# A change to a kernel

A Trainium2 kernel in Tile for eight cores. Each change is traced through the code before it is run; then its result is given, and at the end why.

## The inputs

From the reference program:

~~~python
kernel_name = 'mk_xattn_ffn_d2_seqx_r8_5a8808'
~~~

The reference program's inputs, by name, type and shape, before any split over the cores:

~~~text
x: bfloat16 [32, 128, 128]
ctx_1024: bfloat16 [32, 128, 128]
L0_xattn_W_q: bfloat16 [128, 128]
L0_xattn_W_k: bfloat16 [128, 128]
L0_xattn_W_v: bfloat16 [128, 128]
L0_xattn_W_o: bfloat16 [128, 128]
L0_ffn_norm_w: bfloat16 [128]
L0_ffn_wq: bfloat16 [128, 2048]
L0_ffn_keys: bfloat16 [8, 32, 2, 128]
L0_ffn_expert_down: bfloat16 [1024, 128]
L0_ffn_expert_up: bfloat16 [1024, 128]
L1_xattn_Wq: bfloat16 [128, 128]
L1_xattn_bq: bfloat16 [128]
L1_xattn_Wk: bfloat16 [128, 128]
L1_xattn_bk: bfloat16 [128]
L1_xattn_Wv: bfloat16 [128, 128]
L1_xattn_bv: bfloat16 [128]
L1_xattn_Wo: bfloat16 [128, 128]
L1_xattn_bo: bfloat16 [128]
L1_ffn_rhs: bfloat16 [128, 128]
~~~

## The kernel

This version passes the check below. Parts that the changes do not touch are left out, as marked.

~~~python
import numpy as np
from ml_dtypes import bfloat16
import concourse.tile as tile
from concourse import bass, mybir
DT = mybir.dt
BF, FP, HF = DT.bfloat16, DT.float32, DT.float16
ALU = mybir.AluOpType
AF = mybir.ActivationFunctionType
AX = mybir.AxisListType.X
PSUM = bass.MemoryType.PSUM
NB = 4
STRIDE = (1, 2, 4, 8)
NK = (128, 64, 32, 16)
KOFF = (0, 128, 192, 224)
POFF = (0, 0, 64, 96)
RS8 = 1.0 / float(np.sqrt(8.0))
MAGIC = 12582912.0
BLOCK = object()
class Op:
    __slots__ = ("eng", "name", "fn", "args", "kw")
    def __init__(self, eng, name, fn, args, kw):
        self.eng, self.name, self.fn, self.args, self.kw = eng, name, fn, args, kw
class Alt:
    __slots__ = ("ops",)
    def __init__(self, *ops):
        self.ops = ops
class Alloc:
    __slots__ = ("tag", "make", "uses")
    def __init__(self, tag, make, uses):
        self.tag, self.make, self.uses = tag, make, uses
class Ring:
    def __init__(self, pool, bufs):
        self.pool, self.bufs, self.live, self.freed, self.sch = pool, bufs, {}, set(), None
    def full(self, tag, n):
        q = self.live.get(tag, ())
        return len(q) >= n and q[0] not in self.freed
    def tile(self, shape, dt, tag, name, bufs=None):
        n = bufs or self.bufs
        t = self.pool.tile(shape, dt, tag=tag, name=name, bufs=n)
        q = self.live.setdefault(tag, [])
        if len(q) >= n:
            old = q.pop(0)
            self.sch.dead.add(old)
            self.sch.avail[t.name] = max([a[2] for a in self.sch.acc.get(old, ())], default=0) + 110
        q.append(t.name)
        return t
class Eng:
    def __init__(self, tag, real):
        self._tag, self._real = tag, real
    def __getattr__(self, name):
        fn = getattr(self._real, name)
        return lambda *a, **k: Op(self._tag, name, fn, a, k)
def _box(ap):
    dims = ap.ap
    ps = dims[0][0]
    p0, f0 = divmod(ap.offset, ps) if ps else (0, ap.offset)
    f1 = f0 + sum(st * (n - 1) for st, n in dims[1:])
    return p0, p0 + dims[0][1] - 1, f0, f1
def _cols(ap):
    n = 1
    for _, k in ap.ap[1:]:
        n *= k
    return n
class Streams:
    LAT = {
# ... lines 66 to 69 left out
    }
    def __init__(self, avail, slots):
        self.free = {"PE": 0, "ACT": 1500, "DVE": 200, "POOL": 200}
        self.acc = {}
        self.avail = avail
        self.slots = slots
        self.owner = {}
        self.cols = {}
        self.filler = None
        self.now = 0
        self.patience = 200
        self.dead = set()
    def aps(self, op):
        ws, rs = [], []
        first = True
        for k, a in list(enumerate(op.args)) + list(op.kw.items()):
            if hasattr(a, "dep_tracking_offset"):
                (ws if first else rs).append(a)
                first = False
        return ws, rs
    def clock(self, t):
        k = int(t // 3413)
        if self.cols.get(k - 1, 0) < 3060:
            return 0.834
        return 0.513 if self.cols.get(k - 2, 0) >= 3060 else 0.417
    def dur(self, op, w, rs, start):
        n = _cols(w) if w is not None else 1
        psum = any(r.tensor.name in self.owner for r in rs)
        fp = w is not None and w.dtype == FP
        src = rs[0] if rs else None
        if op.eng == "PE":
            c = self.clock(start)
            n = _cols(rs[1]) if op.name == "matmul" else 128
            f = 1.0
            if src.dtype == FP:
                f = 4.0 if op.name == "matmul" else 2.0
            if op.name == "matmul" and src.ap[0][1] == 32:
                f = 0.55
            return max(27, n * c * f)
        if op.name == "preload_act_table_set":
            return 1283
        nin = max([n] + [_cols(r) for r in rs[:2]])
        ptrs = sum(_cols(r) == 1 for r in rs[1:])
        if op.eng == "ACT":
            return nin * 0.833 + (145 if ptrs else 52) + (43 if n == 1 else 0)
        if op.eng == "POOL":
            if op.kw.get("op") == ALU.pow:
                return 505
            if op.name in ("memset", "tensor_copy"):
                return nin * 0.7 + 110
            if op.name == "tensor_scalar":
                return nin * (1.05 if src.dtype == BF else 1.75) + 120
            return nin * 1.95 + 110
        if op.name == "memset":
            return nin * 0.5 + 60
        if op.name in ("max", "match_replace"):
            return _cols(rs[-1]) * 1.04 + 69
        if op.name == "scalar_tensor_tensor":
            return nin * 1.042 + 69 + 60 * ptrs
        if op.name == "tensor_scalar":
            bf = w.dtype == BF and src.dtype == BF
            return nin * (1.042 if psum else 0.27 if bf else 0.55) + 65 + 60 * ptrs
        if op.name == "tensor_copy" and w.dtype == BF and src.dtype == BF:
            return nin * 0.52 + 66
        return nin * 1.042 + (150 if op.name == "reciprocal" and psum else 69)
    def ready(self, op):
        ws, rs = self.aps(op)
        t = 0
        for ap, wr in [(a, True) for a in ws] + [(a, False) for a in rs]:
            nm = ap.tensor.name
            b = _box(ap)
            t = max(t, self.avail.get(nm, 0))
            for ob, owr, end, eng in self.acc.get(nm, ()):
                if not (wr or owr):
                    continue
                if ob[1] < b[0] or b[1] < ob[0] or ob[3] < b[2] or b[3] < ob[2]:
                    continue
                if eng == op.eng:
                    lat = 0 if eng == "PE" else (130 if owr else 0)
                else:
                    lat = self.LAT[eng][op.eng]
                t = max(t, end + lat)
        return max(t, self.free[op.eng])
    def pick(self, req):
        if not isinstance(req, Alt):
            return self.ready(req), req
        best = None
        for op in req.ops:
            ws, rs = self.aps(op)
            t = self.ready(op)
            end = t + self.dur(op, ws[0], rs, t)
            if best is None or end < best[0]:
                best = (end, t, op)
        return best[1:]
    def done_at(self, tile):
        return max((a[2] for a in self.acc.get(tile.name, ()) if a[1]), default=0)
    def issue(self, op, start):
        if op.eng == "PE" and self.filler is not None:
            while True:
                t = self.free["PE"]
                fill, n = self.filler
                d = n * self.clock(t)
                if t + d + 40 > start:
                    break
                fill()
                self.free["PE"] = t + d
                k = int((t + d) // 3413)
                self.cols[k] = self.cols.get(k, 0) + n
        ws, rs = self.aps(op)
        end = start + self.dur(op, ws[0] if ws else None, rs, start)
        if op.eng == "PE":
            k = int(end // 3413)
            n = _cols(rs[1]) if op.name == "matmul" else 128
            n *= (4 if op.name == "matmul" else 2) if rs[0].dtype == FP else 1
            self.cols[k] = self.cols.get(k, 0) + n * rs[0].ap[0][1] / 128
        self.free[op.eng] = end
        self.now = max(self.now, start)
        for ap, wr in [(a, True) for a in ws] + [(a, False) for a in rs]:
            nm = ap.tensor.name
            assert nm not in self.dead, "tile %s was replaced" % nm
            lst = self.acc.setdefault(nm, [])
            b = _box(ap)
            lst.append((b, wr, end, op.eng))
            if len(lst) > 64:
                del lst[0:16]
            own = self.owner.get(nm)
            if own and op.eng != "PE":
                own[1] -= 1
                if own[1] == 0:
                    self.slots[own[0]].append((end + 100, own[2]))
        return op.fn(*op.args, **op.kw)
    def run(self, streams):
        live = [[pr, g, None, True, None, None] for pr, g in streams]
        while live:
            cands = []
            progress = False
            for st in list(live):
                if st[3]:
                    try:
                        st[2] = st[1].send(st[4])
                    except StopIteration:
                        live.remove(st)
                        progress = True
                        continue
                    st[4] = None
                    st[3] = False
                req = st[2]
                if req is BLOCK:
                    st[3] = True
                    continue
                if isinstance(req, Alloc):
                    free = [k for k in (req.tag if isinstance(req.tag, tuple) else (req.tag,)) if self.slots[k]]
                    if not free:
                        continue
                    pool = min(free, key=lambda k: self.slots[k][0][0])
                    t, tag = self.slots[pool].pop(0)
                    tile = req.make(tag)
                    self.owner[tile.name] = [pool, req.uses, tag]
                    self.avail[tile.name] = t
                    st[3], st[4], st[5] = True, tile, tile.name
                    progress = True
                    break
                t, req = self.pick(req)
                pr = st[0] if not callable(st[0]) else st[0](req.eng)
                own = self.owner.get(st[5])
                if 13.5 <= pr < 25 and own and own[1] > 0 and own[0] in ("l", "t"):
                    pr = 6 + pr / 100
                cands.append((t, pr, st, req.eng, req))
            else:
                if not cands:
                    if progress:
                        continue
                    assert not live, "streams are stuck"
                    return
                t, _, st, eng, op = min(cands, key=lambda c: c[0])
                ws, rs = self.aps(op)
                wait = max(self.patience, 0.5 * self.dur(op, ws[0] if ws else None, rs, t))
                t, _, st, eng, op = min((c for c in cands if c[3] == eng and c[0] <= t + wait), key=lambda c: c[1])
                st[4] = self.issue(op, t)
                st[3] = True
def input_shard_spec():
    return {
        "x": (("core_a", "core_b", "hbm"), None, None),
        "ctx_1024": (("core_a", "core_b", "hbm"), None, None),
    }
# ... lines 255 to 284 left out
def kernel(tc, ins, outs):
    nc = tc.nc
    out = outs[0]
    V, S, G, T = Eng("DVE", nc.vector), Eng("ACT", nc.scalar), Eng("POOL", nc.gpsimd), Eng("PE", nc.tensor)
# ... lines 289 to 292 left out
    with ExitStack() as ctx:
        cp = ctx.enter_context(tc.tile_pool(name="const", bufs=1))
        wk = Ring(ctx.enter_context(tc.tile_pool(name="work", bufs=4)), 4)
        psP = ctx.enter_context(tc.tile_pool(name="psP", bufs=1, space=PSUM))
        pa = ExitStack()
        psA = pa.enter_context(tc.tile_pool(name="psA", bufs=1, space=PSUM))
        def bank(tag, dt=FP, uses=1):
            def make(key):
                pool = pools["B"] if key in ("W", "l2", "S2") else psA if key in ("X", "t") else psP
                n = 1024 if key in PAIR else 512
                return pool.tile([128, n if dt == FP else 2 * n], dt, tag=key, name=key, bufs=1)
            return Alloc(tag, make, uses)
        pools = {}
        PAIR = ("S", "S2", "X")
        nc.scalar.preload_act_table_set("natural_log_exp_and_others")
        x_sb = cp.tile([128, NB, 128], BF, name="x_sb")
        c_sb = cp.tile([128, NB, 128], BF, name="c_sb")
        cf = cp.tile([128, cfn.shape[1]], FP, name="cf")
        cb = cp.tile([128, cbn.shape[1]], BF, name="cb")
        w0 = cp.tile([128, 4, 128], BF, name="w0")
        w1 = cp.tile([128, 5, 128], BF, name="w1")
        wq = cp.tile([128, 2048], BF, name="wq")
        ky = cp.tile([128, 2, 2, 128], BF, name="ky")
        ed = cp.tile([128, 8, 128], BF, name="ed")
        eu = cp.tile([128, 8, 128], BF, name="eu")
        vecs = cp.tile([128, 5], BF, name="vecs")
        bo_pad = cp.tile([128, 128], BF, name="bo_pad")
# ... lines 320 to 324 left out
        for k, n in enumerate(("W_k", "W_v", "W_o")):
            nc.sync.dma_start(out=w0[:, k + 1, :], in_=ins["L0_xattn_" + n][:, :])
        nc.sync.dma_start(out=cb[:, 128:], in_=cbd[:, 128:])
        nc.sync.dma_start(out=wq[:], in_=ins["L0_ffn_wq"][:, :])
        nc.sync.dma_start(
            out=ky[:],
            in_=ins["L0_ffn_keys"].rearrange("(c h) k p j -> (h k) c p j", c=2),
        )
        nc.sync.dma_start(out=ed[:], in_=ins["L0_ffn_expert_down"].rearrange("(n p) d -> p n d", p=128))
        nc.sync.dma_start(out=eu[:], in_=ins["L0_ffn_expert_up"].rearrange("(n p) d -> p n d", p=128))
        for k, n in enumerate(("xattn_Wq", "xattn_Wk", "xattn_Wv", "xattn_Wo", "ffn_rhs")):
            nc.sync.dma_start(out=w1[:, k, :], in_=ins["L1_" + n][:, :])
        for k, n in enumerate(("L0_ffn_norm_w", "L1_xattn_bq", "L1_xattn_bk", "L1_xattn_bv")):
            nc.gpsimd.dma_start(out=vecs[:, k:k + 1], in_=ins[n].rearrange("(p o) -> p o", o=1))
        nc.gpsimd.memset(bo_pad[:], 0.0)
        nc.gpsimd.dma_start(out=bo_pad[0:1, :], in_=ins["L1_xattn_bo"].rearrange("(o p) -> o p", o=1))
        idb = cb[:, 0:128]
        sel = cb[:, 128:1152]
        selA = cb[:, 1152:1664].rearrange("p (g k) -> p g k", g=4)
        selB = cb[:, 1664:2176].rearrange("p (g k) -> p g k", g=4)
        onesrow = cb[:, 2176:2304]
        tokb = cb[:, 2304:2320]
        idf = cf[:, 0:128]
        ropeC = cf[:, 128:136]
        ropeS = cf[:, 136:144]
        hmask = cf[:, 144:160]
        tokf = cf[:, 177:193]
        grpf = cf[:, 193:201]
        nropeC = cf[:, 160:168]
        nropeS = cf[:, 168:176]
        eps5 = cf[:, 176:177]
        done = set()
        def cpy(dst, src, bias=None):
            op = S.copy(dst, src) if bias is None else S.activation(dst, src, AF.Identity, bias=bias)
            if "k3" not in done:
                return op
            return Alt(op, V.tensor_copy(dst, src) if bias is None else V.tensor_scalar(dst, src, bias, None, op0=ALU.add))
        def ln_stats(src, tag):
            mv = wk.tile([128, NB, 2], FP, tag="mv" + tag, name="mv", bufs=1)
            for b in range(NB):
                st = wk.tile([128, 6], FP, tag="bnst", name="st", bufs=8)
                yield V.bn_stats(st[:], src[:, b, :])
                yield V.bn_aggr(mv[:, b, :], st[:])
            return mv
        def rsq(v, scale, eps, tag, bufs=4):
            r = wk.tile(list(v.shape), FP, tag="rs" + tag, name="r", bufs=bufs)
            if tag == "f":
                yield G.tensor_scalar(r[:], v, scale, eps, op0=ALU.mult, op1=ALU.add)
                yield G.tensor_tensor(r[:], r[:], mhalf[:], op=ALU.pow)
            else:
                yield S.activation(r[:], v, AF.Ln, bias=eps5, scale=scale)
                yield S.activation(r[:], r[:], AF.Exp, scale=-0.5)
            return r
        ones = cp.tile([128, 128], BF, name="ones")
        mhalf = cp.tile([128, 1], FP, name="mhalf")
        fill = cp.tile([128, 256], BF, name="fill")
        zero = cp.tile([128, 128], BF, name="zero")
        Kpad = cp.tile([128, NB, 16, 32], BF, name="Kpad")
        Qpad = cp.tile([128, NB, 16, 32], BF, name="Qpad")
        Vh = cp.tile([128, NB, 16, 9], HF, name="Vh")
        nw = cp.tile([128, 1], FP, name="nw")
        def fills():
            yield G.memset(mhalf[:], -0.5)
            yield V.memset(ones[:], 1.0)
            yield V.memset(fill[:], 0.5)
            yield G.memset(zero[:], 0.0)
            sch.free["PE"] = 700
            dm = psA.tile([128, 512], FP, tag="D", name="dm", bufs=1)
            sch.filler = (lambda: nc.tensor.matmul(dm[:, 0:256], ones[:], fill[:], start=True, stop=True)), 256
            for pad in (Qpad, Kpad):
                yield V.memset(pad[:].rearrange("p b h d -> p (b h) d")[:, :, 24:32], 0.0)
            yield V.memset(Kpad[:].rearrange("p b h d -> p (b h) d")[:, :, 24:25], 1.0)
            yield G.memset(Vh[:, :, :, 8:9], 1.0)
            done.add("fill")
        xT = cp.tile([128, NB, 128], BF, name="xT")
        ctxT = cp.tile([128, NB, 128], BF, name="ctxT")
        wqT = cp.tile([128, 1, 128], BF, name="wqT")
        wkvT = cp.tile([128, 2, 128], BF, name="wkvT")
        woT = cp.tile([128, 1, 128], FP, name="woT")
        cs = cp.tile([128, 128], FP, name="cs")
        stats0 = {}
        def tcopy(eng, dst, src, n, ident, tag):
            p = yield bank(tag, BF)
            for k in range(n):
                yield T.transpose(p[:, k * 128:(k + 1) * 128], src(k), ident)
            yield eng(dst, p[:, 0:n * 128].rearrange("p (n t) -> p n t", n=n))
        def start_x():
            yield from tcopy(S.copy, xT[:], lambda k: x_sb[:, k, :], NB, idb, "t")
            yield from tcopy(S.copy, ctxT[:], lambda k: c_sb[:, k, :], NB, idb, "X")
            yield from tcopy(S.copy, woT[:], lambda k: w0[:, 3, :], 1, idb, "l")
            done.add("x")
        def start_w():
            yield from tcopy(V.tensor_copy, wqT[:], lambda k: w0[:, 0, :], 1, idb, "l")
            p = yield bank("l")
            yield T.matmul(p[:, 0:128], ones[:], wqT[:, 0, :], start=True, stop=True)
            yield S.copy(cs[:], p[:, 0:128])
            yield from tcopy(V.tensor_copy, wkvT[:], lambda k: w0[:, 1 + k, :], 2, idb, "l")
            yield V.tensor_copy(nw[:], vecs[:, 0:1])
            done.add("w")
        def start_s():
            mv = yield from ln_stats(x_sb, "0")
            stats0["mv"] = mv
            stats0["r"] = yield from rsq(mv[:, :, 1], 1.0, 1e-5, "0", 1)
            done.add("s0")
        qbank = {}
        def qkv(b0, nb=1):
            n = 16 * nb
            mv0, r0 = stats0["mv"], stats0["r"]
            if b0 == 3:
                while 2 not in qbank:
                    yield BLOCK
                pa_ = qbank[2][:, 512:1024]
            else:
                pa_ = yield (bank("t", FP, 5), bank("l", FP, 5), bank("S", FP, 10))[b0]
                qbank[b0] = pa_
            pq, pk, pv = pa_[:, 0:128], pa_[:, 128:256], pa_[:, 256:384]
            for i in range(nb):
                yield T.matmul(pq[:, i * 128:(i + 1) * 128], xT[:, b0 + i, :], wqT[:, 0, :], start=True, stop=True)
            for i in range(nb):
                yield T.matmul(pk[:, i * 128:(i + 1) * 128], ctxT[:, b0 + i, :], wkvT[:, 0, :], start=True, stop=True)
            for i in range(nb):
                yield T.matmul(pv[:, i * 128:(i + 1) * 128], ctxT[:, b0 + i, :], wkvT[:, 1, :], start=True, stop=True)
            W_ = 128 * nb
            vh3 = Vh[:, b0:b0 + nb].rearrange("p b h d -> p (b h) d")[:, :, 0:8]
            pv3 = pv[:, 0:W_].rearrange("p (n d) -> p n d", d=8)
            yield S.copy(vh3, pv3)
            u1 = wk.tile([128, n, 8], FP, tag="t1k", name="u1", bufs=4)
            u2 = wk.tile([128, n, 4, 2], FP, tag="t2k", name="u2", bufs=4)
            yield V.tensor_tensor(u1[:], pk[:, 0:W_].rearrange("p (n d) -> p n d", d=8),
                            ropeC.unsqueeze(1).to_broadcast([128, n, 8]), op=ALU.mult)
            sw = pk[:, 0:W_].rearrange("p (n k two) -> p n k two", k=4, two=2)
            sS = ropeS.rearrange("p (k two) -> p k two", two=2)
            for a in (0, 1):
                yield V.tensor_tensor(u2[:, :, :, a], sw[:, :, :, 1 - a],
                                sS[:, :, a].unsqueeze(1).to_broadcast([128, n, 4]), op=ALU.mult)
            fk = wk.tile([128, n, 8], FP, tag="ropef", name="f", bufs=4)
            yield G.tensor_tensor(fk[:], u1[:], u2[:].rearrange("p n k two -> p n (k two)"), op=ALU.add)
            t1 = wk.tile([128, nb, 16, 8], FP, tag="t1q", name="t1", bufs=4)
            t2 = wk.tile([128, nb, 16, 4, 2], FP, tag="t2q", name="t2", bufs=4)
# ... lines 464 to 466 left out
            for i in range(nb):
                t = wk.tile([128, 16, 8], FP, tag="tq", name="t", bufs=4)
# ... lines 469 to 478 left out
            fq = wk.tile([128, n, 8], FP, tag="ropef", name="f", bufs=4)
# ... lines 480 to 488 left out
        x1 = cp.tile([128, NB, 128], FP, name="x1")
        STAG = ("X", "S", "X", "S")
        def attn0(b):
            tag = "l"
            ROWS = [slice(32 * j, 32 * j + 32) for j in range(4)]
            def tr(srcs, name):
                p = yield bank(tag, BF)
                for i, src in enumerate(srcs):
                    for g in range(4):
                        yield T.transpose(p[:, (4 * i + g) * 128:(4 * i + g + 1) * 128],
                                    src[:, b, 4 * g:4 * g + 4, :].rearrange("p h d -> p (h d)"), idb)
                n = 4 * len(srcs)
                dst = wk.tile([128, n, 128], BF, tag=name, name=name)
                yield S.copy(dst[:], p[:, 0:128 * n].rearrange("p (g t) -> p g t", g=n))
                return dst
            def scores(c, lhs, rhs):
                sc = yield bank(STAG[b])
                sc = sc[:].rearrange("p (a g k) -> p a g k", a=2, g=4)
                for g in range(4):
                    for a in (0, 1):
                        r = ROWS[2 * c + a]
                        yield T.matmul(sc[:, a, g, :], lhs[r, g, :], rhs[r, g, :], start=True, stop=True)
                return sc
            KQ = yield from tr((Kpad, Qpad), "KQ")
            KT, QT = KQ[:, 0:4, :], KQ[:, 4:8, :]
# ... lines 514 to 517 left out
            QM = yield from tr((Qpad,), "QM")
            done.add("h%d" % b)
            Ps = []
            for c in range(2):
                sc = yield from scores(c, KT, QM)
                P = wk.tile([128, 2, 4, 128], HF, tag="P0", name="P", bufs=8)
# ... lines 524 to 532 left out
            rin = wk.tile([128, 16], FP, tag="rin0", name="rin")
            yield V.reciprocal(rin[:], po3[:, :, 8])
            o = wk.tile([128, 16, 8], FP, tag="o", name="o")
# ... lines 536 to 538 left out
            oT = wk.tile([128, 128], FP, tag="oT", name="oT")
            yield S.copy(oT[:], p[:, 0:128])
            p2 = yield bank(tag, FP, 3)
            yield T.matmul(p2[:, 0:128], idb, x_sb[:, b, :], start=True, stop=False)
            yield T.matmul(p2[:, 0:128], oT[:], woT[:, 0, :], start=False, stop=True)
            st = wk.tile([128, 6], FP, tag="bnst", name="st", bufs=8)
            mv = wk.tile([128, 2], FP, tag="mvf", name="mv")
            yield V.bn_stats(st[:], p2[:, 0:128])
            yield S.copy(x1[:, b, :], p2[:, 0:128])
            yield V.bn_aggr(mv[:], st[:])
            r = yield from rsq(mv[:, 1:2], 1.0 + 1e-5, 1e-10, "f", 4)
            y = wk.tile([128, 128], FP, tag="y", name="y")
# ... lines 551 to 556 left out
        M = cp.tile([128, 512], FP, name="M")
        nidb = cp.tile([128, 128], BF, name="nidb")
        edT = cp.tile([128, 8, 128], BF, name="edT")
        def prep_m():
            kyT = cp.tile([128, 2, 2, 128], BF, name="kyT")
# ... lines 562 to 566 left out
            wT = cp.tile([128, 16, 128], BF, name="wT")
# ... lines 568 to 580 left out
        def prep_ed():
            p = yield bank("l", BF)
            for k in range(8):
                yield T.transpose(p[:, k * 128:(k + 1) * 128], ed[:, k, :], idb)
            yield S.copy(edT[:], p[:].rearrange("p (k d) -> p k d", k=8))
            done.add("E")
        wT1 = cp.tile([128, 4, 128], BF, name="wT1")
        Kbd = cp.tile([128, NB, 4, 256], BF, name="Kbd")
        VA = cp.tile([128, NB, 4, 9], BF, name="VA")
        VB = cp.tile([128, NB, 4, 27], BF, name="VB")
        qr = cp.tile([128, 128], BF, name="qr")
        rsb = cp.tile([128, 128], FP, name="rsb")
        def prep_l1():
# ... lines 594 to 600 left out
            KT1 = cp.tile([128, NB, 128], BF, name="KT1")
# ... lines 602 to 606 left out
            cTp = cp.tile([128, NB, 128], BF, name="cTp")
# ... lines 608 to 628 left out
            rT = cp.tile([128, 128], FP, name="rT")
            yield V.tensor_copy(rT[:], p[:, 0:128])
            am = cp.tile([128, 4], FP, name="am")
# ... lines 632 to 636 left out
            qT = cp.tile([128, 128], BF, name="qT")
# ... lines 638 to 645 left out
        x2 = cp.tile([128, NB, 128], FP, name="x2")
        x2p = []
        yT = cp.tile([128, NB, 128], FP, name="yT")
        ywT = cp.tile([128, NB, 128], BF, name="ywT")
        GT = cp.tile([128, NB, 8, 128], BF, name="GT")
        gdone = [0] * NB
        def ffn_h():
            while "E" not in done or not all("e%d" % b in done for b in range(NB)):
                yield BLOCK
            for b in range(NB):
# ... lines 656 to 669 left out
        def topk(b):
# ... lines 671 to 673 left out
            hl = wk.tile([128, 8, 2, 64], BF, tag="hl", name="hl", bufs=2)
            pm3 = pm[:].rearrange("p (h k) -> p h k", h=8)
            yield S.copy(hl[:, :, 0, :], pm3)
            yield T.matmul(pm3, nidb[:], hl[:, :, 0, :], start=False, stop=True, skip_group_check=True)
            yield S.copy(hl[:, :, 1, :], pm3)
            sim = wk.tile([128, 8, 64], FP, tag="sim", name="sim", bufs=2)
            yield G.tensor_tensor(sim[:], hl[:, :, 0, :], hl[:, :, 1, :], op=ALU.add)
            p = yield bank(tag, BF)
            for h in range(8):
                yield T.transpose(p[:, h * 128:(h + 1) * 128], hl[:, h].rearrange("p a k -> p (a k)"), idb)
            sT = wk.tile([128, 8, 8, 16], BF, tag="sT", name="sT")
            yield S.copy(sT[:].rearrange("p u h t -> p h u t"), p[:].rearrange("p (h u t) -> p h u t", h=8, u=8))
            simT[b] = sT
            done.add("t%d" % b)
            m8 = wk.tile([128, 8, 2, 8], FP, tag="m8", name="m8")
            rest = wk.tile([128, 8, 32], FP, tag="rest", name="rest", bufs=2)
            cand = wk.tile([128, 8, 91], FP, tag="cand", name="cand", bufs=2)
            for h in range(8):
                yield V.max(m8[:, h, 0, :], sim[:, h, 0:32])
            yield G.tensor_tensor(cand[:, :, 0:32], sim[:, :, 32:64], m8[:, :, 0, 0:1].to_broadcast([128, 8, 32]), op=ALU.add)
            for h in range(8):
                yield V.max(m8[:, h, 1, :], sim[:, h, 32:64])
            o = 64
            for i0, i1, nj in ((1, 2, 8), (2, 4, 5), (4, 5, 3), (5, 8, 2)):
                n = i1 - i0
                yield G.tensor_tensor(cand[:, :, o:o + n * nj].rearrange("p h (i j) -> p h i j", i=n),
                                m8[:, :, 0, i0:i1].unsqueeze(3).to_broadcast([128, 8, n, nj]),
                                m8[:, :, 1, 0:nj].unsqueeze(2).to_broadcast([128, 8, n, nj]), op=ALU.add)
                o += n * nj
            for h in range(8):
                yield V.match_replace(rest[:, h, :], m8[:, h, 0, :], sim[:, h, 0:32], -1e30)
            yield G.tensor_tensor(cand[:, :, 32:64], rest[:], m8[:, :, 1, 0:1].to_broadcast([128, 8, 32]), op=ALU.add)
            ca = wk.tile([128, 8, 8], FP, tag="ca", name="ca")
            cr = wk.tile([128, 8, 91], FP, tag="cr", name="cr", bufs=2)
            c2 = wk.tile([128, 8, 8], FP, tag="c2", name="c2")
            for h in range(8):
                yield V.max(ca[:, h, :], cand[:, h, :])
            for h in range(8):
                yield V.match_replace(cr[:, h, :], ca[:, h, :], cand[:, h, :], -1e30)
            for h in range(8):
                yield V.max(c2[:, h, :], cr[:, h, :])
            t0 = wk.tile([128, 8], FP, tag="th0", name="t0")
            yield V.scalar_tensor_tensor(t0[:], ca[:, :, 0], -4e-6, c2[:, :, 7], op0=ALU.mult, op1=ALU.add)
            te = wk.tile([128, 8, 16], FP, tag="the", name="te", bufs=2)
            yield V.tensor_tensor(te[:], t0[:].unsqueeze(2).to_broadcast([128, 8, 16]), tokf.unsqueeze(1).to_broadcast([128, 8, 16]), op=ALU.mult)
            p = yield bank(tag, FP, 2)
            yield T.matmul(p[:, 0:8], te[:].rearrange("p h t -> p (h t)"), grpf, start=True, stop=True)
            th = wk.tile([128, 2, 8], FP, tag="th", name="th")
            yield V.tensor_scalar(th[:, 1, :], p[:, 0:8], 0.0, -1.0, op0=ALU.max, op1=ALU.mult)
            yield V.tensor_scalar(th[:, 0, :], p[:, 0:8], 0.0, None, op0=ALU.max)
            nthr[b] = th
            done.add("k%d" % b)
        units = [(b, u) for b in range(NB) for u in range(8)]
        def ex_s():
            for b, u in units:
                while nthr[b] is None or len(r1q) > 1 or wk.full("r1", 5):
                    yield BLOCK
                r1 = wk.tile([128, 8, 128], BF, tag="r1", name="r1", bufs=5)
                sp = yield bank("S")
                for c in range(2):
                    yield T.matmul(sp[:, c * 512:(c + 1) * 512], simT[b][:, u].rearrange("p h t -> p (h t)"), sel[:, c * 512:(c + 1) * 512], start=True, stop=True)
                if "k3" in done and sch.free["DVE"] + 700 < sch.free["ACT"]:
                    yield V.tensor_scalar(r1[:].rearrange("p k t -> p (k t)"), sp[:], nthr[b][:, 0, u:u + 1], 0.0, op0=ALU.subtract, op1=ALU.max)
                else:
                    yield S.activation(r1[:].rearrange("p k t -> p (k t)"), sp[:], AF.Relu, bias=nthr[b][:, 1, u:u + 1])
                r1q.append((b, u, r1))
            done.add("s")
        def ex_m():
            for _ in units:
                while not r1q or wk.full("r2", 5):
                    yield BLOCK
                b, u, r1 = r1q.pop(0)
                r2 = wk.tile([128, 8, 128], BF, tag="r2", name="r2", bufs=5)
                yield V.tensor_scalar(r2[:], r1[:], 0.0, nthr[b][:, 0, u:u + 1], op0=ALU.is_gt, op1=ALU.mult)
                wq_.append((u, r1, r2))
        def warm(W):
            return lambda: nc.tensor.matmul(W[:, :, 48:64], zero[:], idb.rearrange("p (k t) -> p k t", k=8),
                                            start=False, stop=True, skip_group_check=True)
        def ex_w():
            while any(x not in done for x in ("e0", "e2", "w", "x", "t0", "M", "l1")):
                yield BLOCK
            pa.close()
            pools["B"] = ctx.enter_context(tc.tile_pool(name="psB", bufs=1, space=PSUM, reuse_waits="tile"))
            tx, tt = sch.slots.pop("X")[0][0], sch.slots.pop("t")[0][0]
            sch.slots["W"] = [(tx, "W")]
            sch.slots["l"].append((tx, "l2"))
            sch.slots["S"].append((max(tt, tx), "S2"))
            sch.filler = None
            for b in range(NB):
                for c in range(2):
                    W = yield bank("W")
                    W = W[:].rearrange("p (k t) -> p k t", k=8)
                    for i in range(4):
                        while not wq_:
                            yield BLOCK
                        if i == 3:
                            sch.filler = None
                        u, r1, r2 = wq_.pop(0)
                        o = 16 * (u % 4)
                        for k in range(8):
                            for r in (r1, r2):
                                yield T.matmul(W[:, k, o:o + 16], r[:, k, :], tokb, start=r is r1, stop=r is r2, skip_group_check=True)
                        wk.freed.update((r1.name, r2.name))
                        if i < 3:
                            sch.filler = warm(W), 128
                    fq_.append((b, W))
        def ex_f():
            for _ in range(NB):
                gw = wk.tile([128, 8, 128], BF, tag="gw", name="gw", bufs=2)
                for c in (slice(0, 64), slice(64, 128)):
                    while not fq_ or gdone[fq_[0][0]] < 2:
                        yield BLOCK
                    b, W = fq_.pop(0)
                    yield V.tensor_tensor(gw[:, :, c], W, GT[:, b, :, c], op=ALU.mult)
                p = yield bank("l", FP, 3 if b == NB - 1 else 1)
                yield T.matmul(p[:, 0:128], idf, x1[:, b, :], start=True, stop=False)
                for k in range(8):
                    yield T.matmul(p[:, 0:128], gw[:, k, :], eu[:, k, :], start=False, stop=(k == 7))
                if b == NB - 1:
                    x2p.append(p)
                    wf = yield bank("W", FP, 1 << 30)
                    sch.filler = (lambda: nc.tensor.matmul(wf[:, 0:256], ones[:], fill[:], start=True, stop=True)), 256
                    done.add("x23")
                    sch.patience = 0
                yield cpy(x2[:, b, :], p[:, 0:128])
                done.add("x2%d" % b)
        mp1 = cp.tile([128, NB, 128], BF, name="mp1")
        nc.gpsimd.memset(mp1[:], 0.0)
        res = cp.tile([128, NB, 128], BF, name="res")
        def layer1(b):
            two = b == NB - 1
            def lb(dt=FP, uses=1):
                return bank("S" if two else ("l", "S") if "s" in done else "l", dt, uses)
            st = wk.tile([128, 6], FP, tag="bnst", name="st", bufs=8)
            mv = wk.tile([128, 2], FP, tag="mv1", name="mv")
            def norm(z, x, mv, r):
                if two:
                    yield V.tensor_scalar(z[:], x, mv[:, 0:1], r[:], op0=ALU.subtract, op1=ALU.mult)
                else:
                    m = wk.tile([128, 1], FP, tag="nm", name="m", bufs=8)
                    yield G.tensor_scalar(m[:], mv[:, 0:1], r[:], -1.0, op0=ALU.mult, op1=ALU.mult)
                    op = S.activation(z[:], x, AF.Identity, scale=r[:], bias=m[:])
                    yield Alt(op, V.tensor_scalar(z[:], x, mv[:, 0:1], r[:], op0=ALU.subtract, op1=ALU.mult)) if "k3" in done else op
            xin = x2p[0][:, 0:128] if two else x2[:, b, :]
            yield V.bn_stats(st[:], xin)
            yield V.bn_aggr(mv[:], st[:])
            r = yield from rsq(mv[:, 1:2], 1.0, 1e-5, "1", 4)
            z = wk.tile([128, 128], BF, tag="z1", name="z")
            yield from norm(z, xin, mv, r)
            p = yield lb(BF)
            yield T.transpose(p[:, 0:128], z[:], idb)
            zT1 = wk.tile([128, 128], BF, tag="zT1", name="zT1")
            yield cpy(zT1[:], p[:, 0:128])
            p = yield lb()
            yield T.matmul(p[:, 0:128], wT1[:, 0, :], zT1[:], start=True, stop=True)
            QT1 = wk.tile([128, 128], BF, tag="QT1", name="QT1")
            yield cpy(QT1[:], p[:, 0:128], vecs[:, 1:2])
            wide = two or "s" in done
            for c in range(1 if wide else 2):
                gs = slice(0, 4) if wide else slice(2 * c, 2 * c + 2)
                sc = yield (bank("S", FP, 4) if wide else lb(FP, 4))
                for g in range(gs.start, gs.stop, 2):
                    o = 256 * (g - gs.start)
                    yield T.matmul(sc[:, o:o + 512], QT1[:], Kbd[:, b, g:g + 2, :].rearrange("p g k -> p (g k)"), start=True, stop=True)
                s3 = sc[:, 0:256 * (gs.stop - gs.start)].rearrange("p (g k) -> p g k", k=256)
                for j in range(4):
                    yield V.tensor_reduce(mp1[:, b, 4 * j + gs.start:4 * j + gs.stop], s3[:, :, KOFF[j]:KOFF[j] + NK[j]], axis=AX, op=ALU.max, negate=True)
            p = yield lb(BF)
            yield T.transpose(p[:, 0:128], mp1[:, b, :], idb)
            mT = wk.tile([128, 128], BF, tag="mT1", name="mT")
            yield cpy(mT[:], p[:, 0:128])
            P = wk.tile([128, 4, 2, 128], BF, tag="P0", name="P", bufs=8)
            for c in range(2):
                sc = yield lb()
                s4 = sc[:, 0:512].rearrange("p (g a q) -> p g a q", g=2, a=2)
                for g in (2 * c, 2 * c + 1):
                    for a, sl in ((0, selA), (1, selB)):
                        yield T.matmul(s4[:, g % 2, a, :], Kbd[:, b, g, a * 128:(a + 1) * 128], QT1[:], start=True, stop=False)
                        yield T.matmul(s4[:, g % 2, a, :], sl[:, g, :], mT[:], start=False, stop=True)
                yield S.activation(P[:, 2 * c:2 * c + 2].rearrange("p g a q -> p (g a q)"), sc[:, 0:512], AF.Exp, scale=RS8)
            po = yield lb(FP, 2)
            po3 = po[:, 0:144].rearrange("p (g d) -> p g d", g=4)
            for g in range(4):
                yield T.matmul(po3[:, g, 0:9], P[:, g, 0, :], VA[:, b, g, :], start=True, stop=True)
                yield T.matmul(po3[:, g, 9:36], P[:, g, 1, :], VB[:, b, g, :], start=True, stop=True)
            po4 = po[:, 0:144].rearrange("p (h d) -> p h d", h=16)
            rin = wk.tile([128, 16], FP, tag="rin", name="rin")
            yield V.reciprocal(rin[:], po4[:, :, 8])
            o = wk.tile([128, 16, 8], BF, tag="o1", name="o")
            yield V.tensor_tensor(o[:], po4[:, :, 0:8], rin[:].unsqueeze(2).to_broadcast([128, 16, 8]), op=ALU.mult)
            p = yield lb(BF)
            yield T.transpose(p[:, 0:128], o[:].rearrange("p h d -> p (h d)"), idb)
            oT = wk.tile([128, 128], BF, tag="oT1", name="oT")
            yield cpy(oT[:], p[:, 0:128], vecs[:, 3:4])
            p2 = yield lb(FP, 3)
            yield T.matmul(p2[:, 0:128], idf, x2[:, b, :], start=True, stop=False)
            yield T.matmul(p2[:, 0:128], onesrow, bo_pad[:], start=False, stop=False)
            yield T.matmul(p2[:, 0:128], oT[:], wT1[:, 3, :], start=False, stop=True)
            x3 = wk.tile([128, 128], FP, tag="x3", name="x3")
            st = wk.tile([128, 6], FP, tag="bnst", name="st", bufs=8)
            yield V.bn_stats(st[:], p2[:, 0:128])
            yield cpy(x3[:], p2[:, 0:128])
            mv = wk.tile([128, 2], FP, tag="mv2", name="mv")
            yield V.bn_aggr(mv[:], st[:])
            r = yield from rsq(mv[:, 1:2], 1.0, 1e-5, "2", 4)
            z = wk.tile([128, 128], FP, tag="z2", name="z")
            yield from norm(z, p2[:, 0:128], mv, r)
            a = wk.tile([128, 4], FP, tag="a2", name="a")
# ... lines 882 to 886 left out
            q = wk.tile([128, 128], BF, tag="q2", name="q")
# ... lines 888 to 890 left out
            qT = wk.tile([128, 128], BF, tag="qT2", name="qT")
# ... lines 892 to 894 left out
            f = wk.tile([128, 128], FP, tag="f2", name="f")
            yield V.scalar_tensor_tensor(f[:], p[:, 0:128], a[:, 1:2], rsb[:], op0=ALU.mult, op1=ALU.mult)
            yield V.tensor_tensor(res[:, b, :], f[:], x3[:], op=ALU.add)
        def chain(*gs):
            for g in gs:
                yield from g
        def when(*xs):
            while not all(x in done for x in xs):
                yield BLOCK
        every = cp.tile([128, NB, 8, 128], BF, name="every")
        with tc.collective(replica_groups=[list(range(8))], shared_outs=[every[:]], sems=NB) as cc:
            def gather(b):
                cc.remote_dma_broadcast_einops(every[:, b], res[:, b, :], remote_sem=cc.sems[b], repeat="R p f -> S p R f")
                cc.wait_inc(cc.sems[b], 16, acquire=[every[:, b]])
                nc.sync.dma_start(out=out.rearrange("(r b) t d -> b t r d", r=8)[b], in_=every[:, b])
                yield from ()
            avail = {}
            for t, ns in ((x_sb, 3000), (cb, 3000), (c_sb, 4000), (cf, 3600), (w0, 4100), (wq, 8000), (ky, 8500),
                          (ed, 10000), (eu, 11300), (w1, 12100), (vecs, 6000), (bo_pad, 10000)):
                avail[t.name] = ns
            sch = Streams(avail, {"S": [(0, "S")], "X": [(0, "X")], "t": [(0, "t")], "l": [(0, "l0"), (0, "l1")]})
            wk.sch = sch
            def kprio(b):
                return lambda eng: (17 if eng == "DVE" else 3) + 0.1 * b
            def lprio(b):
                return lambda eng: (26 if eng == "DVE" else 4.5 if b < 2 else 16) + 0.1 * b
            E = mybir.EngineType
            with tc.manual_schedule(engines={E.PE, E.Activation, E.DVE, E.Pool}):
                sch.run([
                    (0, chain(fills())),
                    (1, start_x()),
                    (2, start_w()),
                    (3, start_s()),
                    (10, chain(when("s0", "w", "x", "fill"), qkv(0), attn0(0))),
                    (11, chain(when("s0", "w", "x", "fill"), qkv(1), attn0(1))),
                    (12, chain(when("s0", "w", "x", "fill"), qkv(2), when("h0"), attn0(2))),
                    (13, chain(when("s0", "w", "x", "fill"), qkv(3), when("h1"), attn0(3))),
                    (15, chain(when("w"), prep_m())),
                    (8, chain(when("y0", "M"), topk(0))),
                    (kprio(1), chain(when("y1", "M", "t0"), topk(1))),
                    (kprio(2), chain(when("k0", "y2"), topk(2))),
                    (kprio(3), chain(when("k1", "y3"), topk(3))),
                    (13.2, chain(when("M"), prep_l1())),
                    (18, chain(when("h1"), prep_ed())),
                    (9, ffn_h()),
                    (lambda eng: 5 if "k3" in done else 18, ex_s()),
                    (4, ex_m()),
                    (lambda eng: 5.5 if "k3" in done else 22, ex_w()),
                    (2, ex_f()),
                    (lprio(0), chain(when("x20", "l1", "reload"), layer1(0), gather(0))),
# ... lines 945 to 949 left out
~~~

## The check

Each version is built for the chip and then run in the instruction-level simulator with its race detector on. The run must end, and the outputs must be finite and agree with the reference within bounds. A version can fail by a data race, a semaphore race, a deadlock, NaN or inf, wrong values, a read of memory that it has not written, or a refusal by the build. The simulator fills memory that was never written with NaN and refuses most reads of bytes that still belong to an earlier tile. Tile gives a tile its slot at its first write; tiles of one tag take their slots in the order in which the code first writes them, while other ready work may be reordered; a deadlock over slots is found when the kernel is built. The race detector takes semaphore waits and drains, with what follows from them, as order. Queue order serves between TensorE's matmuls and transposes, except in the row-tile case below; on another engine it does not order a compute instruction's write after an earlier compute instruction's read, whatever the distance. It also counts as data races, when nothing orders them, two engines on one PSUM bank and 32-partition quadrant, reads included; two matmuls from different row tiles of one tiling mode into one bank and quadrant; and two Pool instructions in which different Q7 cores both read or both write the same 16 partitions, the cores being counted from each operand's start partition. A wait on an engine's compute instruction covers its earlier compute instructions. Most reads of SBUF or PSUM bytes last written under another tensor's name are refused, padding included.

## Change 1, to the kernel above

~~~diff
--- before.py
+++ after.py
@@ -167,9 +167,9 @@
         if op.eng == "PE" and self.filler is not None:
             while True:
                 t = self.free["PE"]
-                fill, n = self.filler
+                fill, n, t0 = self.filler
                 d = n * self.clock(t)
-                if t + d + 40 > start:
+                if t + d + 40 > start or t < t0:
                     break
                 fill()
                 self.free["PE"] = t + d
@@ -390,7 +390,7 @@
             yield G.memset(zero[:], 0.0)
             sch.free["PE"] = 700
             dm = psA.tile([128, 512], FP, tag="D", name="dm", bufs=1)
-            sch.filler = (lambda: nc.tensor.matmul(dm[:, 0:256], ones[:], fill[:], start=True, stop=True)), 256
+            sch.filler = (lambda: nc.tensor.matmul(dm[:, 0:256], ones[:], fill[:], start=True, stop=True)), 256, 0
             for pad in (Qpad, Kpad):
                 yield V.memset(pad[:].rearrange("p b h d -> p (b h) d")[:, :, 24:32], 0.0)
             yield V.memset(Kpad[:].rearrange("p b h d -> p (b h) d")[:, :, 24:25], 1.0)
@@ -762,7 +762,10 @@
             for b in range(NB):
                 for c in range(2):
                     W = yield bank("W")
+                    t0 = sch.avail[W.name] + 200
                     W = W[:].rearrange("p (k t) -> p k t", k=8)
+                    if b + c > 0:
+                        sch.filler = warm(W), 128, t0
                     for i in range(4):
                         while not wq_:
                             yield BLOCK
@@ -775,7 +778,7 @@
                                 yield T.matmul(W[:, k, o:o + 16], r[:, k, :], tokb, start=r is r1, stop=r is r2, skip_group_check=True)
                         wk.freed.update((r1.name, r2.name))
                         if i < 3:
-                            sch.filler = warm(W), 128
+                            sch.filler = warm(W), 128, 0
                     fq_.append((b, W))
         def ex_f():
             for _ in range(NB):
@@ -792,7 +795,7 @@
                 if b == NB - 1:
                     x2p.append(p)
                     wf = yield bank("W", FP, 1 << 30)
-                    sch.filler = (lambda: nc.tensor.matmul(wf[:, 0:256], ones[:], fill[:], start=True, stop=True)), 256
+                    sch.filler = (lambda: nc.tensor.matmul(wf[:, 0:256], ones[:], fill[:], start=True, stop=True)), 256, 0
                     done.add("x23")
                     sch.patience = 0
                 yield cpy(x2[:, b, :], p[:, 0:128])
~~~

### Trace

1. The hunks, in order.
- `issue`: the filler tuple gains a third field, `t0`. The loop now also breaks when `t < t0`. No buffer is touched here.
- `fills`: the tuple ends in `, 0`. It concerns bank "D", tile `dm`.
- `ex_w`, head of the loop: `t0 = sch.avail[W.name] + 200`, and for `b + c > 0`, `sch.filler = warm(W), 128, t0` before any unit of that W. This touches tag "W" (one bank, bufs=1), columns 48:64 of each of 8 groups.
- `ex_w`, `if i < 3`: the tuple ends in `, 0`.
- `ex_f`: the tuple ends in `, 0`. It concerns tile `wf`, tag "W".

2. Does the unpacking hold everywhere? `fill, n, t0 = self.filler` needs three fields. The printed setters are `fills`, two in `ex_w` and one in `ex_f`, and all now have three. The other assignments are `None`, which `self.filler is not None` catches. Parts of qkv, attn0, prep_m, prep_l1, ffn_h, topk and layer1 are left out; no setter is printed there. The new name `W.name` is read before W is rearranged, and `self.avail[tile.name] = t` wrote that key in `run` before the tile was sent to the generator. No fault in the Python.

3. Can `t0` make the loop spin or hang? The loop either breaks or adds `d` to `free["PE"]`, with `d = 128 * clock > 0`. `t < t0` only breaks earlier. It ends.

4. Can the filler reach the bank before the old reader? `bank("W")` yields an Alloc, and `run` pops the slot only when `self.slots["W"]` is non-empty. It is refilled when the DVE instruction `V.tensor_tensor(gw[:, :, c], W, GT[...])` is issued, because `own[1]` falls from 1 to 0. So that read precedes every filler of the new W in program order. The filler is then the first write of the new tile and receives the slot, with Tile's wait on the old tile's accessors. Later matmuls sit behind it on TensorE, whose matmuls start and complete in program order. So neither a race nor a PSUM bank collision with DVE arises here. The waited-for DVE read was issued earlier and needs only earlier work, so no cycle over the slot arises either.

5. Can a filler still write the old W after its reader? At `i == 3`, `sch.filler = None` comes before the last unit's matmuls, and `if i < 3` is false afterwards. The old closure is gone before `fq_.append((b, W))`. The new closure binds the new W through `warm(W)`'s parameter. Closed.

6. What does the filler do to the bank's bits and data? `warm` issues `nc.tensor.matmul(W[:, :, 48:64], zero[:], idb..., start=False, stop=True, skip_group_check=True)`. The product is zero. With `start=False`, as the Trainium skill's PSUM page states, the matmul overwrites where the written-bit is clear and accumulates where it is set.

In the passing code the first filler comes after unit i=0 of the same W. Each of that unit's eight r1 matmuls has `start=True`, and each clears the bits of the whole 2 KiB bank over all four quadrants. After k=7 only columns 0:16 of group 7 have bits set. The first warm into 48:64 therefore overwrites with zeros, and the second adds zero to bytes that this W wrote itself. No foreign byte was read.

7. And in the new position, before i=0? Take b=0, c=1, the first trip with `b + c > 0`. The previous W (b=0, c=0) ended with i=3, u=3, `o = 16 * (u % 4) = 48`. Its last pair was k=7: r1 with `start=True` cleared every bit of the bank and set those of group 7, columns 48:64, which are fp32 columns 7*64+48 = 496 to 511. r2 with `start=False` accumulated there.

DVE's read does not change bits. So the state met by the new filler is: groups 0..6, columns 48:64, bits clear, overwritten; group 7, columns 496..511, bits set, accumulated.

8. Whose data lies under columns 496..511? The previous tile W's last unit. The new W has written nothing yet: no `start=True` has been issued into it, since the filler precedes `yield T.matmul(W[:, k, o:o + 16], ..., start=r is r1, ...)`. An accumulate takes the old contents as an input. That is a read, under the new tile's name, of bytes last written under the earlier W's name. The check refuses such a read, and the simulator follows the written-bits, so it distinguishes this place from groups 0..6.

9. Would the final values suffer if the access were allowed? The old value plus zero is finite, and unit i=3 later writes 48:64 with `start=True` on r1. So the output would be right; the fault concerns ownership, not value. The guard `b + c > 0` keeps out only the first W, which follows tag "X".

10. Middle and last trips: b=2, c=0 follows b=1, c=1, whose last unit u=7 also gives o=48. b=3, c=1 follows u=3. Columns 496..511 are in the same state each time.

11. Does the filler fire in that window? It needs `free["PE"] >= t0`, the old read's end plus about 300 ns, and a gap before the next PE operation, while the first matmul of W has not been issued. If `wq_` already holds units, the first matmul goes at about `avail`, TensorE's free time is still below t0, and no filler is issued.

If units lag, for instance at b=1, c=0 when `ex_s` blocks on `nthr[b] is None`, other PE work (topk transposes, `sp` matmuls) moves the free time past t0 and the following gap is filled with warm(W). There are seven such windows, and filling them is what the hunk is for. At least one firing is likely, though the printed lines do not prove it.

12. The remaining places: `wf` in `ex_f` has `start=True`, so its first matmul overwrites and clears. `dm` likewise. Operands `zero` and `idb` are unchanged. PSUM space is unchanged.

13. Weighing: order, slots and values hold. The one fault found is the accumulating first write onto group 7 of the earlier W. It depends on the filler firing before unit 0, which is probable over seven tiles, and on the simulator counting an accumulate as a read. The forecast is a refusal of a read of another tile's data; a pass remains if neither condition bites.

Verdict before the run: it reads memory that it has not written, or goes out of bounds (chance of passing: 30 in 100).

### Result

The version read memory that it had not written, or went out of bounds.

~~~text
concourse.bass_interp.WorkerFailure: Worker process crashed during simulation: 1 (exit code 1), 2 (exit code 1), 3 (exit code 1), 4 (exit code 1), 5 (exit code 1), 6 (exit code 1), 7 (exit code 1), 8 (exit code 1)
Worker 1 raised RuntimeError: Attempt to read data for psum tensor W_1773 (id: 102) accessed memory that's potentially conflicting with
- W_1696 (line 303, id: 101)
(The other workers' errors are in this exception's `raised`, and on stderr.)
~~~

## Trying a fix

Steps 6 to 8 found it: the message's W_1773 (id 102) read bytes still marked as W_1696's (id 101), line 303 being the `bank` allocation. A repair needs a `start=True` write of 48:64 before any filler, yet none between r1 and r2, so `warm` stays unchanged.

~~~diff
--- before.py
+++ after.py
@@ -766,4 +766,6 @@
                     W = W[:].rearrange("p (k t) -> p k t", k=8)
                     if b + c > 0:
+                        yield T.matmul(W[:, :, 48:64], zero[:], idb.rearrange("p (k t) -> p k t", k=8),
+                                       start=True, stop=True, skip_group_check=True)
                         sch.filler = warm(W), 128, t0
                     for i in range(4):
~~~

The added matmul clears the bank's bits and overwrites all eight groups of 48:64 under the new name, so each later `warm` touches only its own zeros. Unit fillers keep `start=False` and cannot clear r1's bits before r2. Seven zero matmuls are added, with no new space. The remaining risks are the changed issue order, the unprinted `LAT` entry for `zero`, and a hidden fault elsewhere; all look small. Chance of passing: 85 in 100.

The patched version passed the check.

The patch cures the fault: the opening matmul clears and overwrites where the filler used to add. The run confirms that the build, the race detector and the values accept seven such matmuls; it does not show which fillers fired, and the patched version was not run on a chip.

The try asked for more than the rule does where it said that a repair needs a `start=True` write of 48:64. A `start=True` matmul on any columns of the bank clears the bank's bits in the quadrants that it writes, so one over all four quadrants, elsewhere in the bank, would also make the first `warm` overwrite.

It gives up filling any gap ahead of the opening matmul, now issued even when units are ready. No other printed filler needs mending.

## Why change 1 failed

The rule is the Trainium skill's PSUM page: a `start=False` matmul adds where the written-bit is set and overwrites where it is clear. Before the change, unit 0's `start=True` matmuls always came ahead of the filler and had cleared the earlier tile's bits. That group 7 is the part meant is likely, since no columns are printed.

On a chip (not run) the old value plus zero would be finite and later overwritten by unit i=3's own `start=True`, after the earlier DVE read. Only the checker objects.

The trace in hindsight. The forecast was right, and for the real cause. Steps 7 and 8 decided it. Recounted and holding: four setters, seven windows, 100 + 200 = 300 ns, `o = 48` for u = 3 and u = 7.

Step 13 is too narrow where it says "a pass remains if neither condition bites": the failure needs both conditions, so one failing is enough for a pass.

Step 11's firing of the filler, with its b=1, c=0 example, was a guess. The result settles that a filler fired before unit 0 of some W and that the simulator counts the add as a read; it does not say which b and c. The patched version passed, so the check met no second fault in it.

To carry over. When a dummy `start=False` matmul is moved ahead of a reused PSUM tile's first `start=True`, work out which written-bits the slot's previous tile left set on the columns it touches, because there it reads the old tile's data even if it adds zero.
